# A change to a kernel

A Trainium2 kernel in raw Bass. Each change is traced through the code before it is run; then its result is given, and at the end why.

## The inputs

From the reference program:

~~~python
kernel_name = 'mk_decoder_preln_d1_seqx_r4_4fdc66'
~~~

The reference program's inputs, by name, type and shape:

~~~text
x: float32 [16, 256, 256]
ctx_1024: float32 [16, 77, 256]
L0_attn_W: float32 [256, 768]
L0_xattn_Wq: float32 [256, 256]
L0_xattn_bq: float32 [256]
L0_xattn_Wk: float32 [256, 256]
L0_xattn_bk: float32 [256]
L0_xattn_Wv: float32 [256, 256]
L0_xattn_bv: float32 [256]
L0_ffn_Wfc_s: float32 [256, 1024]
L0_ffn_bfc_s: float32 [1024]
L0_ffn_Wproj_s: float32 [1024, 256]
L0_ffn_bproj_s: float32 [256]
L0_ffn_Wr: float32 [256, 8]
L0_ffn_Wfc: float32 [8, 256, 1024]
L0_ffn_bfc: float32 [8, 1024]
L0_ffn_Wproj: float32 [8, 1024, 256]
L0_ffn_bproj: float32 [8, 256]
~~~

## The kernel

This version passes the check below. Parts that the changes do not touch are left out, as marked.

~~~python
from contextlib import ExitStack
import concourse.bass as bass
from concourse import mybir
F32 = mybir.dt.float32
F16 = mybir.dt.float16
I32 = mybir.dt.int32
U32 = mybir.dt.uint32
ALU = mybir.AluOpType
ACT = mybir.ActivationFunctionType
AX = mybir.AxisListType
ds = bass.ds
P = 128
LN_EPS = 1e-5
ATTN_EPS = 1e-6
W_SCALE = 256.0
A_SCALE = 16.0
UNSCALE = 1.0 / (W_SCALE * A_SCALE)
LAG = 4
SLOTS = 4
LAST = 4
CONVERT_FROM = 3
def decoder_layer(nc, x, ctx_in, attn_w, wq_in, bq_in, wk_in, bk_in, wv_in, bv_in,
                  fc_s, bfc_s, proj_s, bproj_s, wr_in, fc, bfc, proj, bproj, out):
    B, S, D = x.shape
    CK = ctx_in.shape[1]
    E, _, H = fc.shape
    T = B * S
    TB = S // P
    TILES = T // P
    DK = D // P
    FC = H // P
    BLK = S
    NSH = T // BLK
    NRT = 2 * T // BLK + E - 1
    NBLK = NSH + NRT
    ROW = D + E + 1
    HALVES = 2 * (E + 1)
    SCALE = float(D) ** -0.5
    CONVERT_END = 8
    LOOPS = (NRT - 4) // SLOTS
    assert CONVERT_FROM + LAST < CONVERT_END < NSH - 2 and CONVERT_END % 2 == 0
    PADS = 3
    PAD_STEPS = NRT // PADS
    assert NRT % 4 == 3 and NRT % PADS == 0 and PAD_STEPS == B - 3
    assert S == 256 and D == 256 and H == 1024 and CK <= P
    rows_dram = nc.dram_tensor("rows_by_expert", [NRT * BLK, ROW], F32).ap()
    x2_dram = nc.dram_tensor("x2_residual", [T, D], F32).ap()
    def tiles_of(ap, b):
        return ap.rearrange("(b t p) n -> b p t n", t=TB, p=P)[ds(b, 1)].rearrange("b p t n -> p (b t) n")
    out_rows = out.rearrange("b s d -> (b s) d")
    x_rows = x.rearrange("b s d -> (b s) d")
    with ExitStack() as stack:
        def sb(name, shape, dt):
            return stack.enter_context(nc.sbuf_tensor(name, shape, dt))
        def pb(name, shape, dt=F32):
            return stack.enter_context(nc.psum_tensor(name, shape, dt))
        def sem(name):
            return stack.enter_context(nc.semaphore(name))
# ... lines 59 to 65 left out
        ident = sb("ident", [P, P], F32)
        ident16 = sb("ident16", [P, P], F16)
        earlier = sb("earlier", [P, P], F16)
# ... lines 69 to 71 left out
        bq = bias_cols[:, NB1:NB1 + DK]
        bk = bias_cols[:, NB1 + DK:NB1 + 2 * DK]
# ... lines 74 to 92 left out
        FW = ROW * TB + 512 + 1024 + 512 + 1024 + 1024 + 256
        fbuf = sb("expert_buffers", [P, FW], F32)
        at = [0]
        def cut(n):
            at[0] += n
            return fbuf[:, at[0] - n:at[0]]
# ... lines 99 to 110 left out
        regions = [[tail1, 0, 4096], [tail2, 0, 4096], [fbuf, 0, FW]]
        def lend(n, pattern=None, **dims):
            for r in regions:
                if r[2] - r[1] >= n:
                    r[1] += n
                    ap = r[0][:, r[1] - n:r[1]]
                    return ap.rearrange(pattern, **dims) if pattern else ap
            raise ValueError("no room")
        proj16 = lend(DK * 4 * D).bitcast(F16).rearrange("p (k l n) -> p k l n", k=DK, l=2)
        wk = lend(DK * D, "p (k n) -> p k n", k=DK)
        wv = lend(DK * D, "p (k n) -> p k n", k=DK)
        xn = [lend(TB * D, "p (t n) -> p t n", t=TB) for _ in range(3)]
        xnT = [lend(DK * S).bitcast(F16).rearrange("p (k l n) -> p k l n", k=DK, l=2) for _ in range(2)]
        xnT.append(lend(DK * S, "p (k n) -> p k n", k=DK))
        expk = lend(TB * D, "p (t n) -> p t n", t=TB)
        expq = lend(DK * S, "p (k n) -> p k n", k=DK)
        kfeat = lend(TB * D, "p (t n) -> p t n", t=TB)
        qfeatT = lend(DK * S, "p (k n) -> p k n", k=DK)
        q2T = lend(DK * S, "p (k n) -> p k n", k=DK)
        vones = lend(TB * (D + 1), "p (t n) -> p t n", t=TB)
        state = lend(DK * (D + 1), "p (k n) -> p k n", k=DK)
        ctx_sb = lend(D)
        ctxT = lend(DK * CK, "p (k n) -> p k n", k=DK)
        k2T = lend(DK * CK, "p (k n) -> p k n", k=DK)
        v2 = lend(D)
        bv = lend(D)
        prob = lend(TB * CK, "p (t n) -> p t n", t=TB)
        probT = lend(S)
        wr = lend(DK * E, "p (k n) -> p k n", k=DK)
        pad_row = lend(ROW)
        bias_rows = lend(P)
        flat_stage = [stage1[:, :], stage2[:, :, :].rearrange("p c n -> p (c n)")]
        route = [[tail2, 0, 4096]]
        def scratch(n):
            route[0][1] += n
            return tail2[:, route[0][1] - n:route[0][1]]
        TE = TILES * E
        def te(ap):
            return ap.rearrange("p (t e) -> p t e", e=E)
        hot = [te(scratch(TE)) for _ in range(2)]
        gated = te(scratch(TE))
        picked = scratch(TE).bitcast(F16)[:, 0:TE]
        iota_te = te(scratch(TE))
        iota_i = scratch(TE).bitcast(I32)
# ... lines 155 to 176 left out
        bank0 = pb("bank0", [P, 512])
        bank_kv = pb("bank_kv", [P, 2, 512])
        bank3 = pb("bank3", [P, 512])
        bank_st = pb("bank_st", [P, 2, 512])
        bank6 = pb("bank6", [P, 512])
        bank7 = pb("bank7", [P, 512])
        tr = bank0[:, :].rearrange("p (k n) -> p k n", k=DK)
        qps = bank3[:, :].rearrange("p (k n) -> p k n", k=DK)
        q2ps = bank6[:, :].rearrange("p (k n) -> p k n", k=DK)
        ctxT_ps = bank7[:, 0:DK * CK].rearrange("p (k n) -> p k n", k=DK)
        k2T_ps = bank7[:, 256:256 + DK * CK].rearrange("p (k n) -> p k n", k=DK)
        v2_ps = bank7[:, 0:D]
        sc_ps = bank7[:, 0:TB * CK].rearrange("p (t n) -> p t n", t=TB)
        pT_ps = bank7[:, 0:S]
        pv_ps = bank_kv[:, 0, :].rearrange("p (t n) -> p t n", t=TB)
        lg_ps = bank_kv[:, 1, 0:TB * E].rearrange("p (t n) -> p t n", t=TB)
        count_ps = bank6[:, :].rearrange("p (j n) -> p j n", j=2)
        hid = [bank0, bank3]
        ypair = [bank_kv, bank_st]
        rowT_ps = bank7[:, :].bitcast(F16)
        s = {}
        for name in ("proj_loaded proj_hi proj_lo const_loaded x_loaded ctx_loaded w1_loaded w2_loaded x2_stored pads_stored "
                     "ident16_set ones_set ident_set pow_set biasT_done bias_ready "
                     "sums_step stats_step var_ready rstd_ready xn1_ready xn2_ready xn3_ready "
                     "t1_done t2_done t3_done t1_copied t2_copied t1_split t2_split t3_copied "
                     "kv_done q_done expk_ready v_copied expq_ready reluk_ready reluq_ready kfeat_ready qfeat_ready "
                     "state_done state_copied attn_done z_step x1_ready "
                     "ctxT_done ctxT_copied k2v2_done k2_ready v2_ready q2_done q2_ready "
                     "scores_done smax_step smax_ready p_ready rinv_ready pT_done pT_copied pv_done x2_ready "
                     "logits_done logits_copied max_step top_step top_ready hi_step xf_ready w1_hi w2_hi w1_lo w2_lo "
                     "route_step route_iota exp_gate counts_done picked_ready routed rows_sent "
                     "up_done gelu_done g_hi g_ready down_done y_read y_ready rowT_done xT_ready "
                     "meta_taken carried xrow_loaded x2blk_loaded b2_loaded y_stored0 y_stored1 y_added").split():
            s[name] = sem(name)
        block = stack.enter_context(nc.Block())
        def live(b):
            return not isinstance(b, int) or 0 <= b < B
        def got(eng, name, b):
            eng.wait_ge(s[name], b + 1)
        def got_if(eng, name, b):
            if isinstance(b, int):
                b = min(b, B - 1)
                if b < 0:
                    return
            eng.wait_ge(s[name], b + 1)
        def apart(eng):
            eng.wait_ge(s["ones_set"], 1)
        def steps(eng, step, first, end):
            for i in range(-2, first):
                step(i)
            with eng.Fori(first, end) as i:
                step(i)
            for i in range(end, B + LAG + 1):
                step(i)
        def half_of(i):
            if isinstance(i, int) and not LAG <= i < B:
                return 2 * E + i if i in (0, 1) else None
            return i - LAG
        def part_count(i):
            if isinstance(i, int) and not LAG <= i < B:
                return min(max(i, 0), 2)
            return i - (LAG - 2)
# ... lines 239 to 255 left out
        def is_last(G):
            return isinstance(G, int) and G == NBLK - 1
        def next_kind(G, routed):
            if is_last(G):
                return None
            return "routed" if routed or (isinstance(G, int) and G == NSH - 1) else "shared"
        w1_half = fc.rearrange("e (k p) f -> (e k) p f", p=P)
        w2_half = proj.rearrange("e (h c p) n -> (e h) p c n", p=P, c=4)
        @block.sync
        def _(sp):
            def load(dst, src):
                sp.dma_start(dst, src).then_inc(s["const_loaded"], 16)
            sp.dma_start(rows[:, 0:TB, 0:D], tiles_of(x_rows, 0)).then_inc(s["x_loaded"], 16)
            for k in range(DK):
                rows_k = slice(k * P, (k + 1) * P)
                sp.dma_start(flat_stage[k][:, 0:3 * D], attn_w[rows_k, :]).then_inc(s["proj_loaded"], 16)
                sp.dma_start(flat_stage[k][:, 3 * D:4 * D], wq_in[rows_k, :]).then_inc(s["proj_loaded"], 16)
            load(wk, wk_in.rearrange("(k p) n -> p k n", p=P))
            load(wv, wv_in.rearrange("(k p) n -> p k n", p=P))
            load(wr, wr_in.rearrange("(k p) n -> p k n", p=P))
            load(bias_rows[0:E * FC, :], bfc.rearrange("e (c p) -> (e c) p", p=P))
            load(bias_rows[E * FC:NB1, :], bfc_s.rearrange("(c p) -> c p", p=P))
            load(bias_rows[NB1:NB1 + DK, :], bq_in.rearrange("(k p) -> k p", p=P))
            load(bias_rows[NB1 + DK:NB1 + 2 * DK, :], bk_in.rearrange("(k p) -> k p", p=P))
            load(bv, bv_in.rearrange("(a n) -> a n", a=1).broadcast_to([P, D]))
            w1_shared = fc_s.rearrange("(k p) f -> k p f", p=P)
            w2_shared = proj_s.rearrange("(h c p) n -> h p c n", p=P, c=4)
            def load_half(half, before):
                shared = isinstance(half, int) and half >= 2 * E
                a = w1_shared[half - 2 * E] if shared else w1_half[ds(half, 1)].rearrange("a p f -> p (a f)")
                c = w2_shared[half - 2 * E] if shared else w2_half[ds(half, 1)].rearrange("a p c n -> p (a c) n")
                sp.wait_ge(s["w1_lo"], before)
                sp.dma_start(stage1[:, :], a).then_inc(s["w1_loaded"], 16)
                sp.wait_ge(s["w2_lo"], before)
                sp.dma_start(stage2[:, :, :], c).then_inc(s["w2_loaded"], 16)
            def step(i):
                if isinstance(i, int) and i == 0:
                    sp.wait_ge(s["proj_lo"], 1)
                if (half := half_of(i)) is not None:
                    load_half(half, part_count(i))
                if not isinstance(i, int) or 1 <= i <= PAD_STEPS:
                    n = i - 1
                    sp.dma_start(rows_dram.rearrange("(n q p) w -> n p q w", p=P, q=PADS * TB)[ds(n, 1)]
                                 .rearrange("n p q w -> p (n q) w"),
                                 pad_row.rearrange("p (q w) -> p q w", q=1).broadcast_to([P, PADS * TB, ROW]))\
                        .then_inc(s["pads_stored"], 16)
                b = i + 3
                if (isinstance(b, int) and 1 <= b < B) or not isinstance(b, int):
                    sp.wait_ge(s["x_loaded"], b * 16)
                    sp.dma_start(rows[:, ds(b * TB, TB), 0:D], tiles_of(x_rows, b)).then_inc(s["x_loaded"], 16)
                if live(i - 1):
                    b = i - 1
                    sp.wait_ge(s["ctxT_done"], b)
                    sp.dma_start(ctx_sb[0:CK, :], ctx_in[ds(b, 1)].rearrange("b s d -> s (b d)"))\
                        .then_inc(s["ctx_loaded"], 16)
                if live(i - 3):
                    b = i - 3
                    got(sp, "x2_ready", b)
                    sp.wait_ge(s["x2_stored"], b * 16)
                    sp.dma_start(tiles_of(x2_dram, b), rows[:, ds(b * TB, TB), 0:D])\
                        .then_inc(s["x2_stored"], 16)
# ... lines 317 to 320 left out
            def load_b2(G, e):
                sp.wait_ge(s["y_read"], G)
                src = bproj_s.rearrange("(a n) -> a n", a=1) if isinstance(e, int) else bproj[ds(e, 1)]
                sp.dma_start(b2blk, src.broadcast_to([P, D])).then_inc(s["b2_loaded"], 16)
            def finish_shared(G, parity):
                got(sp, "y_ready", G)
                sp.dma_start(tiles_of(out_rows, G), ybuf[parity]).then_inc(s[f"y_stored{parity}"], 16)
            def shared_block(G, parity):
                if isinstance(G, int) and G == 0:
                    sp.wait_ge(s["x2_stored"], B * 16)
                else:
                    sp.wait_ge(s["y_ready"], G)
                sp.dma_start(x2blk, tiles_of(x2_dram, G)).then_inc(s["x2blk_loaded"], 16)
                load_b2(G, E)
                if not (isinstance(G, int) and G == 0):
                    finish_shared(G - 1, 1 - parity)
# ... lines 337 to 346 left out
            def load_rows(n):
                sp.wait_ge(s["meta_taken"], n)
                sp.dma_start(xrow, tiles_of(rows_dram, n)).then_inc(s["xrow_loaded"], 16)
            def expert_of(n):
                return sp.value_load(blk_expert[0:1, ds(n, 1)], min_val=0, max_val=E - 1)
# ... lines 352 to 361 left out
        def _(pool):
            pool.memset(minus_half[:, :], -0.5)
            pool.memset(pad_row, 0.0).then_inc(s["pow_set"], 1)
            pool.memset(ident[:, :], 0.0).then_inc(s["pow_set"], 1)
            pool.memset(earlier[:, :], 1.0).then_inc(s["pow_set"], 1)
            pool.wait_ge(s["pow_set"], 2)
# ... lines 368 to 373 left out
            pool.wait_ge(s["ident_set"], 1)
            pool.tensor_copy(ident16[:, :], ident[:, :]).then_inc(s["ident16_set"], 1)
            def convert_lo(half, before):
                pool.wait_ge(s["w1_hi"], before + 1)
                pool.tensor_tensor(w1[:, ds(half * 2048 + 1024, 1024)], stage1[:, :], w1[:, ds(half * 2048, 1024)],
                                   ALU.subtract).then_inc(s["w1_lo"], 1)
            def step(i):
                if (half := half_of(i)) is not None:
                    convert_lo(half, part_count(i))
                if not isinstance(i, int) or i < B + LAG - 1:
                    pool.wait_ge(s["var_ready"], i + 3)
                    pool.tensor_tensor(rstd[:, :], var_eps[:, :], minus_half[:, :], ALU.pow)\
                        .then_inc(s["rstd_ready"], 1)
# ... lines 387 to 406 left out
            def add_block(n, slot):
# ... lines 408 to 416 left out
                for t in range(TB):
                    pool.indirect_dma_start(
                        out=out_rows, out_offset=bass.IndirectOffsetOnAxis(ap=token[slot][:, t:t + 1].bitcast(U32), axis=0),
                        in_=ybuf[slot % 2][:, t, :], in_offset=None, bounds_check=last_token, oob_is_err=False,
                        compute_op=ALU.add).then_inc(s["y_added"], 16)
            add_block(0, 0)
            with pool.Fori(0, (NRT - 3) // SLOTS) as j:
# ... lines 424 to 429 left out
        def _(act):
            def copy(dst, src, name):
                act.activation(dst, src, ACT.Copy).then_inc(s[name], 1)
            def convert_w1(half, before):
                act.wait_ge(s["w1_loaded"], (before + 1) * 16)
                act.activation(w1[:, ds(half * 2048, 1024)], stage1[:, :], ACT.Copy, scale=W_SCALE)
                act.activation(stage1[:, :], stage1[:, :], ACT.Copy, scale=W_SCALE).then_inc(s["w1_hi"], 1)
            def convert_w2(half, before):
                act.wait_ge(s["w2_loaded"], (before + 1) * 16)
                act.activation(w2[:, ds(half * 2048, 1024)], flat_stage[1], ACT.Copy, scale=W_SCALE)\
                    .then_inc(s["w2_hi"], 1)
            def step(i):
                if live(i):
                    got(act, "t1_done", i)
                    act.activation(xnT[0][:, :, 0, :], tr, ACT.Copy, scale=A_SCALE).then_inc(s["t1_copied"], 1)
                if live(i - 1):
                    got(act, "state_done", i - 1)
                    copy(state, bank_st[:, :, 0:D + 1], "state_copied")
                if (half := half_of(i)) is not None:
                    convert_w1(half, part_count(i))
                if live(i - 3):
                    b = i - 3
                    got(act, "smax_ready", b)
                    got_if(act, "pT_done", b - 1)
                    for t in range(TB):
                        op = act.activation(prob[:, t, :], sc_ps[:, t, :], ACT.Exp, bias=nbias[:, t:t + 1],
                                            scale=SCALE, accum_out=psum_p[:, t:t + 1])
                    op.then_inc(s["p_ready"], 1)
                if (half := half_of(i)) is not None:
                    convert_w2(half, part_count(i))
                if live(i):
                    got(act, "kv_done", i)
                    got_if(act, "kfeat_ready", i - 1)
                    act.activation(expk, bank_kv[:, :, 0:D], ACT.Exp, scale=UNSCALE).then_inc(s["expk_ready"], 1)
                    got_if(act, "state_done", i - 1)
                    act.activation(kfeat, bank_kv[:, :, 0:D], ACT.Relu, scale=UNSCALE).then_inc(s["reluk_ready"], 1)
                    act.activation(vones[:, :, 0:D], bank_kv[:, :, D:2 * D], ACT.Copy, scale=UNSCALE)\
                        .then_inc(s["v_copied"], 1)
                    got(act, "q_done", i)
                    got_if(act, "qfeat_ready", i - 1)
                    act.activation(expq, qps, ACT.Exp, scale=UNSCALE).then_inc(s["expq_ready"], 1)
                if live(i - 3):
                    got(act, "pT_done", i - 3)
                    got_if(act, "pv_done", i - 4)
                    copy(probT[0:CK, :], pT_ps[0:CK, :], "pT_copied")
                if live(i - 2):
                    got(act, "t2_done", i - 2)
                    act.activation(xnT[1][:, :, 0, :], tr, ACT.Copy, scale=A_SCALE).then_inc(s["t2_copied"], 1)
                if live(i):
                    got_if(act, "attn_done", i - 1)
                    act.activation(qfeatT, qps, ACT.Relu, scale=UNSCALE).then_inc(s["reluq_ready"], 1)
                if live(i - 2):
                    got(act, "ctxT_done", i - 2)
                    copy(ctxT, ctxT_ps, "ctxT_copied")
                if isinstance(i, int) and i == B + LAG - 1:
                    got(act, "rowT_done", 0)
                    copy(xT[0].rearrange("p k l n -> p (k l n)"), rowT_ps, "xT_ready")
                if live(i - 4):
                    got(act, "t3_done", i - 4)
                    copy(xnT[2], tr, "t3_copied")
                if isinstance(i, int) and i == 0:
                    act.wait_ge(s["biasT_done"], 1)
                    copy(bias_cols[:, :], bank6[:, 0:NB1 + 2 * DK], "bias_ready")
                    act.wait_ge(s["bias_ready"], 1)
                if live(i - 2):
                    got(act, "k2v2_done", i - 2)
                    for m in range(DK):
                        op = act.activation(k2T[:, m, :], k2T_ps[:, m, :], ACT.Identity, bias=bk[:, m:m + 1])
                    op.then_inc(s["k2_ready"], 1)
                    got(act, "q2_done", i - 2)
                    for m in range(DK):
                        op = act.activation(q2T[:, m, :], q2ps[:, m, :], ACT.Identity, bias=bq[:, m:m + 1],
                                            scale=UNSCALE)
                    op.then_inc(s["q2_ready"], 1)
            act.wait_ge(s["proj_loaded"], 2 * DK * 16)
            for k in range(DK):
                op = act.activation(proj16[:, k, 0, :], flat_stage[k], ACT.Copy, scale=W_SCALE)
            op.then_inc(s["proj_hi"], 1)
            steps(act, step, LAG + 1, B)
            act.wait_ge(s["route_step"], 1)
            act.activation(edlog, dlog, ACT.Exp).then_inc(s["exp_gate"], 1)
            def convert_last(half, w, stage, loaded, done):
                act.wait_ge(s[loaded], (HALVES - 2 * E + half + 1) * 16)
                act.activation(w[:, half * 2048:half * 2048 + 1024], stage, ACT.Copy, scale=W_SCALE).then_inc(s[done], 1)
            def body(G, parity, routed, before, at_start=False, slot=0, prior=None):
                e = E
                if routed:
                    e = act.value_load(blk_expert[0:1, ds(G - NSH, 1)], min_val=0, max_val=E - 1)
                for f in range(FC):
# ... lines 519 to 522 left out
                    act.activation(g32[f % 2], hid[f % 2][:, 0:BLK], ACT.Gelu_apprx_tanh, bias=bias,
                                   scale=UNSCALE).then_inc(s["gelu_done"], 1)
                    if f == 5 and not is_last(G):
                        got(act, "rowT_done", G + 1)
# ... lines 527 to 536 left out
        def _(dve):
            route_count = [0]
            def chain(op, name, count, own=False):
                op.then_inc(s[name], 1)
                if own:
                    apart(dve)
                dve.wait_ge(s[name], count)
            def layer_norm(n, b):
                got_if(dve, f"t{n + 1}_done", b - 1)
                if n == 2:
                    got_if(dve, "xf_ready", b - 1)
                for t in range(TB):
                    r = rows[:, ds(b * TB + t, 1), 0:D].rearrange("p a n -> p (a n)")
                    op = dve.tensor_scalar(xn[n][:, t, :], r, mv[:, n, t, 0:1],
                                           rstd[:, n * TB + t:n * TB + t + 1], ALU.subtract, ALU.mult)
                op.then_inc(s[f"xn{n + 1}_ready"], 1)
            def split_lo(n):
                dve.scalar_tensor_tensor(xnT[n][:, :, 1, :], tr, A_SCALE, xnT[n][:, :, 0, :], ALU.mult, ALU.subtract)\
                    .then_inc(s[f"t{n + 1}_split"], 1)
            def step(i):
# ... lines 557 to 564 left out
                for n, b in ((1, i - 2), (2, i - 4), (0, i + 1)):
                    if live(b):
                        layer_norm(n, b)
                if isinstance(i, int) and i == -1:
                    dve.wait_ge(s["proj_hi"], 1)
                    for k in range(DK):
                        op = dve.scalar_tensor_tensor(proj16[:, k, 1, :], flat_stage[k], W_SCALE, proj16[:, k, 0, :],
                                                      ALU.mult, ALU.subtract)
                    op.then_inc(s["proj_lo"], 1)
                if live(i - 3):
                    b = i - 3
                    got(dve, "scores_done", b)
                    got_if(dve, "p_ready", b - 1)
                    chain(dve.reduce_max(nmax[:, :], sc_ps, AX.X, negate=True), "smax_step", b + 1)
                    dve.tensor_scalar(nbias[:, :], nmax[:, :], SCALE, None, ALU.mult).then_inc(s["smax_ready"], 1)
                if live(i - 4):
                    b = i - 4
# ... lines 582 to 585 left out
                    chain(dve.tensor_scalar(hi, xn[2], A_SCALE, None, ALU.mult), "hi_step", b + 1)
                    dve.scalar_tensor_tensor(lo, xn[2], A_SCALE, hi, ALU.mult, ALU.subtract).then_inc(s["xf_ready"], 1)
                if live(i - 5):
                    b = i - 5
# ... lines 590 to 604 left out
                if live(i):
                    got(dve, "reluk_ready", i)
                    dve.scalar_tensor_tensor(kfeat, expk, 1.0, kfeat, ALU.min, ALU.add).then_inc(s["kfeat_ready"], 1)
                if live(i - 2):
                    got(dve, "t2_copied", i - 2)
# ... lines 610 to 623 left out
                if live(i):
                    got(dve, "reluq_ready", i)
                    dve.scalar_tensor_tensor(qfeatT, expq, 1.0, qfeatT, ALU.min, ALU.add).then_inc(s["qfeat_ready"], 1)
                if live(i - 3):
                    b = i - 3
# ... lines 629 to 635 left out
                if norms:
# ... lines 637 to 648 left out
                            op = dve.bn_aggr(mv[:, n, t, :], stats[:, n, t, :])
                    chain(op, "stats_step", i + 3)
                    dve.tensor_scalar(var_eps[:, :].rearrange("p (n t) -> p n t", n=3), mv[:, :, :, 1], LN_EPS, None,
                                      ALU.add).then_inc(s["var_ready"], 1)
                if live(i - 2):
                    b = i - 2
                    got(dve, "k2_ready", b)
                    dve.tensor_tensor(v2[0:CK, :], v2_ps[0:CK, :], bv[0:CK, :], ALU.add).then_inc(s["v2_ready"], 1)
            dve.memset(mv[:, :, :, :], 1.0)
            dve.memset(vones[:, :, D:D + 1], 1.0)
            dve.memset(ones16[:, :], 1.0).then_inc(s["ones_set"], 1)
            dve.wait_ge(s["ones_set"], 1)
            steps(dve, step, LAG + 2, B - 2)
            def then(op):
                route_count[0] += 1
                chain(op, "route_step", route_count[0])
            def over_e(ap):
                return ap.rearrange("p (t a) -> p t a", a=1).broadcast_to([P, TILES, E])
            dve.wait_ge(s["top_ready"], B)
            then(dve.tensor_tensor(dlog, top[:, :, 1], top[:, :, 0], ALU.subtract))
            dve.wait_ge(s["route_iota"], 4)
            dve.tensor_copy(iota_te.rearrange("p t e -> p (t e)"), iota_i)
# ... lines 671 to 723 left out
            def evacuate(G, parity, shared, prior=None):
# ... lines 725 to 739 left out
                if shared:
                    dve.wait_ge(s["x2blk_loaded"], 16 * (G + 1))
                    dve.tensor_tensor(ybuf[parity], ybuf[parity], x2blk, ALU.add).then_inc(s["y_ready"], 1)
                else:
                    for t in range(TB):
                        op = dve.tensor_scalar(ybuf[parity][:, t, :], ybuf[parity][:, t, :], gate[parity][:, t:t + 1], None, ALU.mult)
                    op.then_inc(s["y_ready"], 1)
            def split_last(half, w, stage, ready, done, chunk):
                dve.wait_ge(s[ready], HALVES - 2 * E + half + 1)
                cols = slice(chunk * 512, chunk * 512 + 512)
                op = dve.scalar_tensor_tensor(w[:, half * 2048 + 1024:half * 2048 + 2048][:, cols], stage[:, cols], W_SCALE,
                                              w[:, half * 2048:half * 2048 + 1024][:, cols], ALU.mult, ALU.subtract)
                if chunk == 1:
                    op.then_inc(s[done], 1)
            def body(G, parity, routed, before, at_start=False, slot=-1, prior=None):
                for f in range(FC):
                    c = FC * G + f
# ... lines 757 to 787 left out
        def _(pe):
            def tile(t):
                return slice(t * P, (t + 1) * P)
            def transpose_norm(n):
                for t in range(TB):
                    for k in range(DK):
                        op = pe.transpose(tr[:, k, tile(t)], xn[n][:, t, tile(k)], ident[:, :])
                return op
            PASSES = ((0, 0), (0, 1), (1, 0))
            def project_q(dst, first, x):
                for m in range(DK):
                    for k in range(DK):
                        for a, c in PASSES:
                            op = pe.matmul(dst[:, m, :], proj16[:, k, c, first + m * P:first + (m + 1) * P],
                                           x[:, k, a, :], start=(k, a, c) == (0, 0, 0), stop=(k, a, c) == (DK - 1, 1, 0))
                return op
            def transpose_rows(source):
                for k in range(DK):
                    for part in range(2):
                        for t in range(TB):
                            at = ((k * 2 + part) * TB + t) * P
                            op = pe.transpose(rowT_ps[:, at:at + P], source(t, part, k), ident16[:, :])
                op.then_inc(s["rowT_done"], 1)
            def shared_source(G):
                def source(t, part, k):
                    at = part * D + k * P
                    return rows16[:, ds(G * TB + t, 1), at:at + P].rearrange("p a n -> p (a n)")
                return source
            def step(i):
                if live(i):
                    got(pe, "xn1_ready", i)
                    got_if(pe, "t3_copied", i - 5)
                    transpose_norm(0).then_inc(s["t1_done"], 1)
                if live(i - 1):
                    b = i - 1
                    got(pe, "kfeat_ready", b)
                    got(pe, "v_copied", b)
                    got_if(pe, "x1_ready", b - 1)
                    for m in range(DK):
                        for t in range(TB):
                            op = pe.matmul(bank_st[:, m, 0:D + 1], kfeat[:, t, tile(m)], vones[:, t, :],
                                           start=t == 0, stop=t == TB - 1)
                    op.then_inc(s["state_done"], 1)
                if live(i - 3):
                    b = i - 3
                    got(pe, "q2_ready", b)
                    got(pe, "v2_ready", b)
                    for t in range(TB):
                        for m in range(DK):
                            op = pe.matmul(sc_ps[:, t, :], q2T[:, m, tile(t)], k2T[:, m, :], start=m == 0, stop=m == DK - 1)
                    op.then_inc(s["scores_done"], 1)
                if live(i):
                    if isinstance(i, int) and i == 0:
                        pe.wait_ge(s["proj_lo"], 1)
                    got(pe, "t1_split", i)
                    got_if(pe, "x2_ready", i - 4)
                    got_if(pe, "logits_copied", i - 5)
                    for t in range(TB):
                        for k in range(DK):
                            for a, c in PASSES:
                                op = pe.matmul(bank_kv[:, t, :], xnT[0][:, k, a, tile(t)], proj16[:, k, c, D:3 * D],
                                               start=(k, a, c) == (0, 0, 0), stop=(k, a, c) == (DK - 1, 1, 0))
                    op.then_inc(s["kv_done"], 1)
                    got_if(pe, "reluq_ready", i - 1)
                    op = project_q(qps, 0, xnT[0])
                    op.then_inc(s["q_done"], 1)
                if isinstance(i, int) and i == 0:
                    pe.wait_ge(s["const_loaded"], 8 * 16)
                    n = NB1 + 2 * DK
                    pe.transpose(bank6[:, 0:n], bias_rows[0:n, :], ident[0:n, 0:n]).then_inc(s["biasT_done"], 1)
                if live(i - 3):
                    got(pe, "p_ready", i - 3)
                    for t in range(TB):
                        op = pe.transpose(pT_ps[0:CK, tile(t)], prob[:, t, :], ident[:, :])
                    op.then_inc(s["pT_done"], 1)
                if live(i - 2):
                    got(pe, "xn2_ready", i - 2)
                    got_if(pe, "t1_split", i)
                    transpose_norm(1).then_inc(s["t2_done"], 1)
                if live(i - 1):
# ... lines 868 to 870 left out
                    for t in range(TB):
                        for m in range(DK):
                            op = pe.matmul(bank_st[:, t, 0:D + 1], qfeatT[:, m, tile(t)], state[:, m, :],
                                           start=m == 0, stop=m == DK - 1)
                    op.then_inc(s["attn_done"], 1)
                if live(i - 2):
                    b = i - 2
                    pe.wait_ge(s["ctx_loaded"], (b + 1) * 16)
                    got_if(pe, "pT_copied", b - 1)
                    for k in range(DK):
                        op = pe.transpose(ctxT_ps[:, k, :], ctx_sb[0:CK, tile(k)], ident[0:CK, 0:CK])
                    op.then_inc(s["ctxT_done"], 1)
                if live(i - 3):
                    b = i - 3
                    got(pe, "pT_copied", b)
                    got_if(pe, "v_copied", i)
                    for t in range(TB):
                        op = pe.matmul(pv_ps[:, t, :], probT[0:CK, tile(t)], v2[0:CK, :], start=True, stop=True)
                    op.then_inc(s["pv_done"], 1)
                if isinstance(i, int) and i == B + LAG - 1:
                    pe.wait_ge(s["ident16_set"], 1)
                    got(pe, "k2_ready", B - 1)
                    got(pe, "v2_ready", B - 1)
                    got(pe, "pT_copied", B - 1)
                    got(pe, "xf_ready", 0)
                    transpose_rows(shared_source(0))
                if live(i - 4):
                    got(pe, "xn3_ready", i - 4)
                    got_if(pe, "t2_split", i - 2)
                    transpose_norm(2).then_inc(s["t3_done"], 1)
                if live(i - 2):
                    b = i - 2
                    got(pe, "ctxT_copied", b)
                    for m in range(DK):
                        for k in range(DK):
                            pe.matmul(k2T_ps[:, m, :], wk[:, k, tile(m)], ctxT[:, k, :], start=k == 0, stop=k == DK - 1)
                    for k in range(DK):
                        op = pe.matmul(v2_ps[0:CK, :], ctxT[:, k, :], wv[:, k, :], start=k == 0, stop=k == DK - 1)
                    op.then_inc(s["k2v2_done"], 1)
                    got(pe, "t2_split", b)
                    if isinstance(b, int) and b == 0:
                        pe.wait_ge(s["bias_ready"], 1)
                    got_if(pe, "q2_ready", b - 1)
                    op = project_q(q2ps, 3 * D, xnT[1])
                    op.then_inc(s["q2_done"], 1)
                if live(i - 4):
                    got(pe, "t3_copied", i - 4)
                    got_if(pe, "v_copied", i)
                    for t in range(TB):
                        for k in range(DK):
                            op = pe.matmul(lg_ps[:, t, :], xnT[2][:, k, tile(t)], wr[:, k, :], start=k == 0, stop=k == DK - 1)
                    op.then_inc(s["logits_done"], 1)
            pe.wait_ge(s["ident_set"], 1)
            steps(pe, step, LAG + 1, B)
            xrow16 = xrow.bitcast(F16)
            def routed_source(t, part, k):
                at = part * D + k * P
                return xrow16[:, t, at:at + P]
            def up(G, parity, e, f):
                c = FC * G + f
                if not (isinstance(c, int) and c < 2):
                    pe.wait_ge(s["gelu_done"], c - 1)
                x = xT[parity]
                for k in range(DK):
                    w_hi, w_lo = (w1[:, ds(e * 4096 + (k * 2048 + part * 1024 + f * P), P)] for part in range(2))
                    pe.matmul(hid[f % 2][:, 0:BLK], w_hi, x[:, k, 0, :], start=k == 0, stop=False)
                    pe.matmul(hid[f % 2][:, 0:BLK], w_hi, x[:, k, 1, :], start=False, stop=False)
                    op = pe.matmul(hid[f % 2][:, 0:BLK], w_lo, x[:, k, 0, :], start=False, stop=k == DK - 1)
                op.then_inc(s["up_done"], 1)
# ... lines 940 to 952 left out
            held = [E]
            def body(G, parity, routed, before, at_start=False, slot=0, prior=None):
                def expert_of(n):
                    return pe.value_load(blk_expert[0:1, ds(n, 1)], min_val=0, max_val=E - 1)
# ... lines 957 to 996 left out
_INS = ['x', 'ctx_1024', 'L0_attn_W', 'L0_xattn_Wq', 'L0_xattn_bq', 'L0_xattn_Wk', 'L0_xattn_bk', 'L0_xattn_Wv',
        'L0_xattn_bv', 'L0_ffn_Wfc_s', 'L0_ffn_bfc_s', 'L0_ffn_Wproj_s', 'L0_ffn_bproj_s', 'L0_ffn_Wr',
        'L0_ffn_Wfc', 'L0_ffn_bfc', 'L0_ffn_Wproj', 'L0_ffn_bproj']
def kernel(**inputs):
# ... lines 1001 to 1005 left out
    for name in _INS:
        a = np.ascontiguousarray(inputs[name])
        arrays["in_" + name] = a
        args.append(nc.dram_tensor("in_" + name, a.shape, mybir.dt.from_np(a.dtype), kind="ExternalInput").ap())
    out = nc.dram_tensor("out", inputs["x"].shape, F32, kind="ExternalOutput").ap()
# ... lines 1011 to 1014 left out
~~~

## The check

Each version is built for the chip and then run in the instruction-level simulator with its race detector on. The run must end, and the outputs must be finite and agree with the reference within bounds. A version can fail by a data race, a semaphore race, a deadlock, NaN or inf, wrong values, a read of memory that it has not written, or a refusal by the build. The simulator fills memory that was never written with NaN and refuses most reads of bytes that still belong to an earlier tile.

## Change 1, to the kernel above

~~~diff
--- before.py
+++ after.py
@@ -35,7 +35,7 @@
     NBLK = NSH + NRT
     ROW = D + E + 1
     HALVES = 2 * (E + 1)
-    SCALE = float(D) ** -0.5
+    SCALE = float(D) ** -0.5 / (A_SCALE * A_SCALE)
     CONVERT_END = 8
     LOOPS = (NRT - 4) // SLOTS
     assert CONVERT_FROM + LAST < CONVERT_END < NSH - 2 and CONVERT_END % 2 == 0
@@ -116,7 +116,8 @@
                     ap = r[0][:, r[1] - n:r[1]]
                     return ap.rearrange(pattern, **dims) if pattern else ap
             raise ValueError("no room")
-        proj16 = lend(DK * 4 * D).bitcast(F16).rearrange("p (k l n) -> p k l n", k=DK, l=2)
+        proj16 = lend(DK * 3 * D).bitcast(F16).rearrange("p (k l n) -> p k l n", k=DK, l=2)
+        fold = lend(DK * D, "p (k n) -> p k n", k=DK)
         wk = lend(DK * D, "p (k n) -> p k n", k=DK)
         wv = lend(DK * D, "p (k n) -> p k n", k=DK)
         xn = [lend(TB * D, "p (t n) -> p t n", t=TB) for _ in range(3)]
@@ -126,12 +127,14 @@
         expq = lend(DK * S, "p (k n) -> p k n", k=DK)
         kfeat = lend(TB * D, "p (t n) -> p t n", t=TB)
         qfeatT = lend(DK * S, "p (k n) -> p k n", k=DK)
-        q2T = lend(DK * S, "p (k n) -> p k n", k=DK)
         vones = lend(TB * (D + 1), "p (t n) -> p t n", t=TB)
         state = lend(DK * (D + 1), "p (k n) -> p k n", k=DK)
         ctx_sb = lend(D)
         ctxT = lend(DK * CK, "p (k n) -> p k n", k=DK)
-        k2T = lend(DK * CK, "p (k n) -> p k n", k=DK)
+        key16 = lend(DK * CK).bitcast(F16).rearrange("p (k l n) -> p k l n", k=DK, l=2)
+        row16 = lend(CK).bitcast(F16).rearrange("p (l n) -> p l n", l=2)
+        sixteen = lend(P // 2).bitcast(F16)
+        fold_cols = lend(2 * DK + 1)
         v2 = lend(D)
         bv = lend(D)
         prob = lend(TB * CK, "p (t n) -> p t n", t=TB)
@@ -139,6 +142,11 @@
         wr = lend(DK * E, "p (k n) -> p k n", k=DK)
         pad_row = lend(ROW)
         bias_rows = lend(P)
+        wq = xn[1]
+        wkT, wqT = xnT[2], xn[2]
+        key_bias = fold_cols[:, 0:DK]
+        row_cols = fold_cols[:, DK:2 * DK]
+        row_bias = fold_cols[:, 2 * DK:2 * DK + 1]
         flat_stage = [stage1[:, :], stage2[:, :, :].rearrange("p c n -> p (c n)")]
         route = [[tail2, 0, 4096]]
         def scratch(n):
@@ -182,7 +190,10 @@
         bank7 = pb("bank7", [P, 512])
         tr = bank0[:, :].rearrange("p (k n) -> p k n", k=DK)
         qps = bank3[:, :].rearrange("p (k n) -> p k n", k=DK)
-        q2ps = bank6[:, :].rearrange("p (k n) -> p k n", k=DK)
+        wT_ps = [bank7[:, :].rearrange("p (k n) -> p k n", k=DK), bank6[:, :].rearrange("p (k n) -> p k n", k=DK)]
+        fold_ps = bank7[:, :].rearrange("p (k n) -> p k n", k=DK)
+        cols_ps = bank6[:, 0:2 * DK + 1]
+        row_ps = bank7[:, 256 + DK * CK:256 + DK * CK + CK]
         ctxT_ps = bank7[:, 0:DK * CK].rearrange("p (k n) -> p k n", k=DK)
         k2T_ps = bank7[:, 256:256 + DK * CK].rearrange("p (k n) -> p k n", k=DK)
         v2_ps = bank7[:, 0:D]
@@ -201,7 +212,8 @@
                      "t1_done t2_done t3_done t1_copied t2_copied t1_split t2_split t3_copied "
                      "kv_done q_done expk_ready v_copied expq_ready reluk_ready reluq_ready kfeat_ready qfeat_ready "
                      "state_done state_copied attn_done z_step x1_ready "
-                     "ctxT_done ctxT_copied k2v2_done k2_ready v2_ready q2_done q2_ready "
+                     "wkT_done wqT_done wkT_copied wqT_copied fold_done cols_done fold_ready sixteen_set "
+                     "ctxT_done ctxT_copied k2v2_done key_hi v2_ready key_ready "
                      "scores_done smax_step smax_ready p_ready rinv_ready pT_done pT_copied pv_done x2_ready "
                      "logits_done logits_copied max_step top_step top_ready hi_step xf_ready w1_hi w2_hi w1_lo w2_lo "
                      "route_step route_iota exp_gate counts_done picked_ready routed rows_sent "
@@ -269,7 +281,7 @@
             for k in range(DK):
                 rows_k = slice(k * P, (k + 1) * P)
                 sp.dma_start(flat_stage[k][:, 0:3 * D], attn_w[rows_k, :]).then_inc(s["proj_loaded"], 16)
-                sp.dma_start(flat_stage[k][:, 3 * D:4 * D], wq_in[rows_k, :]).then_inc(s["proj_loaded"], 16)
+            load(wq, wq_in.rearrange("(k p) n -> p k n", p=P))
             load(wk, wk_in.rearrange("(k p) n -> p k n", p=P))
             load(wv, wv_in.rearrange("(k p) n -> p k n", p=P))
             load(wr, wr_in.rearrange("(k p) n -> p k n", p=P))
@@ -445,6 +457,9 @@
                 if live(i - 1):
                     got(act, "state_done", i - 1)
                     copy(state, bank_st[:, :, 0:D + 1], "state_copied")
+                if isinstance(i, int) and i == 1:
+                    act.wait_ge(s["wqT_done"], 1)
+                    copy(wqT, wT_ps[1], "wqT_copied")
                 if (half := half_of(i)) is not None:
                     convert_w1(half, part_count(i))
                 if live(i - 3):
@@ -491,19 +506,23 @@
                     act.wait_ge(s["biasT_done"], 1)
                     copy(bias_cols[:, :], bank6[:, 0:NB1 + 2 * DK], "bias_ready")
                     act.wait_ge(s["bias_ready"], 1)
+                    act.wait_ge(s["wkT_done"], 1)
+                    copy(wkT, wT_ps[0], "wkT_copied")
+                if isinstance(i, int) and i == 1:
+                    act.wait_ge(s["fold_done"], 1)
+                    act.activation(fold, fold_ps, ACT.Copy, scale=A_SCALE)
+                    act.wait_ge(s["cols_done"], 1)
+                    act.activation(fold_cols, cols_ps, ACT.Copy, scale=A_SCALE).then_inc(s["fold_ready"], 1)
+                    act.wait_ge(s["fold_ready"], 1)
                 if live(i - 2):
                     got(act, "k2v2_done", i - 2)
                     for m in range(DK):
-                        op = act.activation(k2T[:, m, :], k2T_ps[:, m, :], ACT.Identity, bias=bk[:, m:m + 1])
-                    op.then_inc(s["k2_ready"], 1)
-                    got(act, "q2_done", i - 2)
-                    for m in range(DK):
-                        op = act.activation(q2T[:, m, :], q2ps[:, m, :], ACT.Identity, bias=bq[:, m:m + 1],
-                                            scale=UNSCALE)
-                    op.then_inc(s["q2_ready"], 1)
-            act.wait_ge(s["proj_loaded"], 2 * DK * 16)
+                        act.activation(key16[:, m, 0, :], k2T_ps[:, m, :], ACT.Identity, bias=key_bias[:, m:m + 1])
+                    act.activation(row16[0:1, 0, :], row_ps[0:1, :], ACT.Identity, bias=row_bias[0:1, :])\
+                        .then_inc(s["key_hi"], 1)
+            act.wait_ge(s["proj_loaded"], DK * 16)
             for k in range(DK):
-                op = act.activation(proj16[:, k, 0, :], flat_stage[k], ACT.Copy, scale=W_SCALE)
+                op = act.activation(proj16[:, k, 0, :], flat_stage[k][:, 0:3 * D], ACT.Copy, scale=W_SCALE)
             op.then_inc(s["proj_hi"], 1)
             steps(act, step, LAG + 1, B)
             act.wait_ge(s["route_step"], 1)
@@ -543,6 +562,8 @@
                 dve.wait_ge(s[name], count)
             def layer_norm(n, b):
                 got_if(dve, f"t{n + 1}_done", b - 1)
+                if n == 1 and isinstance(b, int) and b == 0:
+                    dve.wait_ge(s["cols_done"], 1)
                 if n == 2:
                     got_if(dve, "xf_ready", b - 1)
                 for t in range(TB):
@@ -568,7 +589,7 @@
                 if isinstance(i, int) and i == -1:
                     dve.wait_ge(s["proj_hi"], 1)
                     for k in range(DK):
-                        op = dve.scalar_tensor_tensor(proj16[:, k, 1, :], flat_stage[k], W_SCALE, proj16[:, k, 0, :],
+                        op = dve.scalar_tensor_tensor(proj16[:, k, 1, :], flat_stage[k][:, 0:3 * D], W_SCALE, proj16[:, k, 0, :],
                                                       ALU.mult, ALU.subtract)
                     op.then_inc(s["proj_lo"], 1)
                 if live(i - 3):
@@ -652,10 +673,16 @@
                                       ALU.add).then_inc(s["var_ready"], 1)
                 if live(i - 2):
                     b = i - 2
-                    got(dve, "k2_ready", b)
+                    got(dve, "key_hi", b)
+                    for m in range(DK):
+                        dve.scalar_tensor_tensor(key16[:, m, 1, :], k2T_ps[:, m, :], key_bias[:, m:m + 1],
+                                                 key16[:, m, 0, :], ALU.add, ALU.subtract)
+                    dve.scalar_tensor_tensor(row16[0:1, 1, :], row_ps[0:1, :], row_bias[0:1, :], row16[0:1, 0, :],
+                                             ALU.add, ALU.subtract).then_inc(s["key_ready"], 1)
                     dve.tensor_tensor(v2[0:CK, :], v2_ps[0:CK, :], bv[0:CK, :], ALU.add).then_inc(s["v2_ready"], 1)
             dve.memset(mv[:, :, :, :], 1.0)
             dve.memset(vones[:, :, D:D + 1], 1.0)
+            dve.memset(sixteen, A_SCALE).then_inc(s["sixteen_set"], 1)
             dve.memset(ones16[:, :], 1.0).then_inc(s["ones_set"], 1)
             dve.wait_ge(s["ones_set"], 1)
             steps(dve, step, LAG + 2, B - 2)
@@ -813,8 +840,30 @@
                     at = part * D + k * P
                     return rows16[:, ds(G * TB + t, 1), at:at + P].rearrange("p a n -> p (a n)")
                 return source
+            def transpose_weight(dst, w):
+                for k in range(DK):
+                    for m in range(DK):
+                        op = pe.transpose(dst[:, m, tile(k)], w[:, k, tile(m)], ident[:, :])
+                return op
+            def fold_weights():
+                pe.wait_ge(s["wkT_copied"], 1)
+                pe.wait_ge(s["wqT_copied"], 1)
+                for m in range(DK):
+                    for k in range(DK):
+                        op = pe.matmul(fold_ps[:, m, :], wkT[:, k, tile(m)], wqT[:, k, :], start=k == 0, stop=k == DK - 1)
+                op.then_inc(s["fold_done"], 1)
+                for col, w, bias in ((0, wqT, bk), (DK, wkT, bq)):
+                    for m in range(DK):
+                        for k in range(DK):
+                            pe.matmul(cols_ps[:, col + m:col + m + 1], w[:, k, tile(m)], bias[:, k:k + 1],
+                                      start=k == 0, stop=k == DK - 1)
+                for k in range(DK):
+                    op = pe.matmul(cols_ps[0:1, 2 * DK:2 * DK + 1], bq[:, k:k + 1], bk[:, k:k + 1],
+                                   start=k == 0, stop=k == DK - 1)
+                op.then_inc(s["cols_done"], 1)
             def step(i):
                 if live(i):
+                    got_if(pe, "t2_split", i - 3)
                     got(pe, "xn1_ready", i)
                     got_if(pe, "t3_copied", i - 5)
                     transpose_norm(0).then_inc(s["t1_done"], 1)
@@ -830,11 +879,18 @@
                     op.then_inc(s["state_done"], 1)
                 if live(i - 3):
                     b = i - 3
-                    got(pe, "q2_ready", b)
+                    got(pe, "t2_split", b)
+                    got(pe, "key_ready", b)
                     got(pe, "v2_ready", b)
-                    for t in range(TB):
-                        for m in range(DK):
-                            op = pe.matmul(sc_ps[:, t, :], q2T[:, m, tile(t)], k2T[:, m, :], start=m == 0, stop=m == DK - 1)
+                    if isinstance(b, int) and b == 0:
+                        pe.wait_ge(s["sixteen_set"], 1)
+                    for t in range(TB):
+                        for l in range(2):
+                            pe.matmul(sc_ps[:, t, :], sixteen[0:1, :], row16[0:1, l, :], start=l == 0, stop=False)
+                        for k in range(DK):
+                            for a, c in PASSES:
+                                op = pe.matmul(sc_ps[:, t, :], xnT[1][:, k, a, tile(t)], key16[:, k, c, :],
+                                               start=False, stop=(k, a, c) == (DK - 1, 1, 0))
                     op.then_inc(s["scores_done"], 1)
                 if live(i):
                     if isinstance(i, int) and i == 0:
@@ -852,9 +908,13 @@
                     op = project_q(qps, 0, xnT[0])
                     op.then_inc(s["q_done"], 1)
                 if isinstance(i, int) and i == 0:
-                    pe.wait_ge(s["const_loaded"], 8 * 16)
+                    pe.wait_ge(s["const_loaded"], 9 * 16)
                     n = NB1 + 2 * DK
                     pe.transpose(bank6[:, 0:n], bias_rows[0:n, :], ident[0:n, 0:n]).then_inc(s["biasT_done"], 1)
+                    transpose_weight(wT_ps[0], wk).then_inc(s["wkT_done"], 1)
+                if isinstance(i, int) and i == 1:
+                    pe.wait_ge(s["bias_ready"], 1)
+                    transpose_weight(wT_ps[1], wq).then_inc(s["wqT_done"], 1)
                 if live(i - 3):
                     got(pe, "p_ready", i - 3)
                     for t in range(TB):
@@ -877,6 +937,8 @@
                     b = i - 2
                     pe.wait_ge(s["ctx_loaded"], (b + 1) * 16)
                     got_if(pe, "pT_copied", b - 1)
+                    if isinstance(b, int) and b == 0:
+                        pe.wait_ge(s["fold_ready"], 1)
                     for k in range(DK):
                         op = pe.transpose(ctxT_ps[:, k, :], ctx_sb[0:CK, tile(k)], ident[0:CK, 0:CK])
                     op.then_inc(s["ctxT_done"], 1)
@@ -889,7 +951,7 @@
                     op.then_inc(s["pv_done"], 1)
                 if isinstance(i, int) and i == B + LAG - 1:
                     pe.wait_ge(s["ident16_set"], 1)
-                    got(pe, "k2_ready", B - 1)
+                    got(pe, "key_ready", B - 1)
                     got(pe, "v2_ready", B - 1)
                     got(pe, "pT_copied", B - 1)
                     got(pe, "xf_ready", 0)
@@ -903,16 +965,14 @@
                     got(pe, "ctxT_copied", b)
                     for m in range(DK):
                         for k in range(DK):
-                            pe.matmul(k2T_ps[:, m, :], wk[:, k, tile(m)], ctxT[:, k, :], start=k == 0, stop=k == DK - 1)
+                            pe.matmul(k2T_ps[:, m, :], fold[:, k, tile(m)], ctxT[:, k, :], start=k == 0, stop=k == DK - 1)
+                    for k in range(DK):
+                        pe.matmul(row_ps[0:1, :], row_cols[:, k:k + 1], ctxT[:, k, :], start=k == 0, stop=k == DK - 1)
                     for k in range(DK):
                         op = pe.matmul(v2_ps[0:CK, :], ctxT[:, k, :], wv[:, k, :], start=k == 0, stop=k == DK - 1)
                     op.then_inc(s["k2v2_done"], 1)
-                    got(pe, "t2_split", b)
-                    if isinstance(b, int) and b == 0:
-                        pe.wait_ge(s["bias_ready"], 1)
-                    got_if(pe, "q2_ready", b - 1)
-                    op = project_q(q2ps, 3 * D, xnT[1])
-                    op.then_inc(s["q2_done"], 1)
+                if isinstance(i, int) and i == 1:
+                    fold_weights()
                 if live(i - 4):
                     got(pe, "t3_copied", i - 4)
                     got_if(pe, "v_copied", i)
~~~

### Trace

1. Hunks in order.
- `SCALE` is divided by 256.
- `proj16` shrinks to 3*D columns; `fold` is new.
- `q2T` and `k2T` go; `key16`, `row16`, `sixteen`, `fold_cols` arrive.
- Aliases: `wq = xn[1]`, `wkT = xnT[2]`, `wqT = xn[2]`.
- PSUM views: `wT_ps` (bank7, bank6), `fold_ps` (bank7), `cols_ps` (bank6), `row_ps` (bank7).
- Semaphore list changes.
- SP: wq becomes a const load.
- ACT: copies of wqT, wkT, fold, fold_cols; key and row high parts; `proj_loaded` target DK*16.
- DVE: `cols_done` wait, narrower proj split, low parts, `sixteen` memset.
- PE: weight transposes, `fold_weights`, a `t2_split` wait, new scores, `const_loaded` 9*16, fold/row matmuls.

2. Sizes. DK=2, TB=2. `NRT = 2B+E-1 = 3(B-3)` gives B=E+8. With LAST=4 weight halves left over, B-4+4=2E, so E=8 and B=16. `proj16` takes 1536 words and `fold` 512, together the former 2048, so wk, wv and xn keep their places. The expert buffer loses 512 and 2*CK words and gains 3*CK+64+5, a net saving for CK<=128. There is no room problem.

3. Does `row_ps` fit its bank? It ends at 256+3*CK, so it needs CK<=85. The printed assertion allows up to 128. The slices `[0:CK]` of 128-partition buffers suggest fewer than 128. With CK=77, row_ps is columns 410:487, clear of k2T_ps 256:410 and v2_ps 0:256. This stays a small risk.

4. Algebra. `transpose_weight` puts w[i,d] at partition d, free i. Then `fold_ps[:, m, :]` = sum over d of Wk[i,d]Wq[j,d], with i on partitions. `k2T_ps[:, m]` = sum over i of fold[i,j]ctx[c,i]: the key in x space. Columns 0:2 are Wq·bk by j, columns 2:4 are Wk·bq by i, and column 4 is bq·bk. Each is scaled by 16. Scores are (16 xn)(16 key) + 16*(16 row) = 256 times the true scores, and `SCALE` carries 1/256 both in `nbias` and in the Exp. Values agree; the hi/lo split keeps three of the four products.

5. Loads. Const loads are wq, wk, wv, wr, four into bias_rows, and bv: nine, and 9*16 is their full sum. `proj_loaded` has two loads, DK*16=32. `flat_stage[k][:, 0:3*D]` matches both the DMA and proj16's 768 columns.

6. Banks 6 and 7 at the start. i=0: the bias transpose fills bank6 and the wk transpose fills bank7. i=1: PE waits `bias_ready` before writing bank6 again. `fold_weights` waits `wkT_copied` (bank7 free) and `wqT_copied` (bank6 free). ACT reads bank7 after `fold_done` while PE works in bank6, a different bank; it reads bank6 after `cols_done`. PE's first ctxT into bank7 waits `fold_ready`. All closed.

7. Does ACT read unwritten PSUM in column 4, partitions 1..127? The wq transpose wrote all of bank6, all 128 partitions. A one-partition matmul with start clears bits, not data, as the Trainium skill's PSUM page says. The bytes are finite, and only `row_bias[0:1]` is used.

8. Aliases. DVE writes xn[1] first at i=2, after `dve.wait_ge(s["cols_done"], 1)`, which follows the wq transposes in PE order. xn[2] is written by DVE at i=4, after that same wait. xnT[2] is rewritten by ACT at i=4 after `t3_done`, later in PE order than the fold. Fine.

9. Is there a cycle at i=1? ACT copies t1(1) and the state, then waits `wqT_done`. PE reaches that after kv(1) and q(1), which need `t1_split(1)` and `reluq_ready(0)`. `t1_copied(1)` is already out. DVE step 1 needs rstd from Pool step 0, which needs `w1_hi` 1 from ACT step 0. Pool step 1 wants `w1_hi` 2, now behind the wqT wait, but DVE needs that result only in step 2.
ACT's `w2_hi` 2 is also behind it. If DVE's w2 split preceded t1_split in step 1, that would lock; these DVE lines are left out, so it cannot be settled.
DVE step 2 waits `cols_done` from PE step 1, whose attention needs `state_copied(0)`, copied before the ACT wait. No printed cycle.

10. Removed q2 block. It carried `got(pe, "t2_split", b)`, which kept PE off bank0 while DVE split. The new `got_if(pe, "t2_split", i - 3)` before `transpose_norm(0)` covers the same event: at i=3 it waits for b=0, in the loop for b=i-3. Beyond B, `transpose_norm(2)` waits t2_split(i-2) before bank0 is used again. The bias wait moved to i=1.

11. xnT[1] now lives a step longer. scores(b) reads it at step b+3, before `transpose_norm(1)` for b+1 in the same PE step. ACT overwrites only after `t2_done`, and the TensorE page gives program-order completion of matmuls. Scores wait `t2_split(b)` for both halves.

12. Key path. ACT writes the high parts after `k2v2_done`, DVE reads bank7 after `key_hi`, and PE's scores wait `key_ready` and `v2_ready`. Thus ACT, DVE and PE take turns on bank7. key16 is rewritten for b+1 only after k2v2(b+1), which follows scores(b) on PE. fold_cols reach ACT through its own `fold_ready` wait and DVE through `key_hi`. `sixteen` is covered by `sixteen_set` at b=0. At B+3 the row transposes wait `key_ready` and `v2_ready` of B-1.

13. Operands. Each DVE low-part op has one PSUM tensor, one SBUF tensor and a [P,1] fp32 scalar, with fp16 output to SBUF: legal. The K=1 matmul is fp16 on both sides, starting at partition 0. Accumulation over row and key terms starts once per t.

14. Moved buffers in `fbuf`: `wr` moves down and is read until logits(B-1) at B+3, while ACT may fill xT[0]. The cut lines are left out, so any new overlap is undecidable. Other moved buffers are finished by then or covered by the B+3 waits.

15. Forecast: the arithmetic, waits and bank turns all close. The riskiest new access is the reuse of xn[1] as wq, closed by DVE's `cols_done` wait. What remains is unseen: the order of the DVE splits, and the `fbuf` overlap. A pass is expected.

Verdict before the run: it passes the check (chance of passing: 77 in 100).

### Result

The version passed the check.

## Why change 1 passed

A near version failed with a data race:

~~~text
PsumBankConflict: PSUM bank conflict (core 0): PE WRITE(bank0) and the earlier DVE READ(bank0) both use PSUM bank 0, partitions 0-31, and nothing orders them: the earlier instruction is DVE instruction #55 and engine PE is only synchronized with DVE instructions through #53.
[cut]
~~~

From that version to this one:

~~~diff
--- before.py
+++ after.py
@@ -864,4 +864,5 @@
             def step(i):
                 if live(i):
+                    got_if(pe, "t2_split", i - 3)
                     got(pe, "xn1_ready", i)
                     got_if(pe, "t3_copied", i - 5)
~~~

Bank0 holds `tr`. In step i, PE runs `transpose_norm(1)` for block i-2, and DVE's `split_lo(1)` reads `tr` before `t2_split`. The removed `got(pe, "t2_split", b)` held PE in that same step.

From step 4 on, `transpose_norm(2)` waits `got_if(pe, "t2_split", i - 2)`. In steps 2 and 3, `live(i - 4)` is false, so the next bank0 write is `transpose_norm(0)` of step 3 or 4. `xn1_ready` does not protect it: DVE's step i-1 issues `layer_norm(0, i)` ahead of the t2 split. The wait on `t2_split` in the scores comes after the write.

Only `got_if(pe, "t2_split", i - 3)` closes this, for block 0 at step 3 and block 1 at step 4. The near version differs by that line alone. Its message reports PE writing bank0 against an earlier DVE read, with PE synchronized only through DVE #53, not #55. The pair is likely the step-3 transpose and block 0's split; the message does not name them.

The deciding rule comes from the message and the PSUM page: two engines on one bank and quadrant need an order. The page adds that the chip does not arbitrate but raises `PSUM_COLLISION`. The near version on a chip: not run.

The trace in hindsight. The forecast was right. Step 10 decided it: it tied the removed wait to bank0 and to the added one. It did not show that steps 3 and 4 alone depend on the new line, and step 15 named the reuse of `xn[1]` as riskiest instead.



Guesses and left-out lines: B and E in step 2 take `LAST` as the leftover halves; in step 9 the order of the DVE splits and the `state_copied` wait; the `fbuf` overlap in step 14. The pass settles, for the check, the doubts of steps 3, 9 and 14: `row_ps` fits, nothing locks, no overlap was reported.

To carry over. When a change removes a block that carried a wait, list the next writer of the same PSUM bank in the first pipeline steps by hand, where a later stage's wait is not yet live. Check that the wait replacing it stands before that write, not just before the next reader.
